# Moving the mixer's stores of x2 and out_rows from the SP queue to the Pool queue

A Trainium2 kernel in raw Bass, reviewed for correctness before it was run.

## The reference

~~~python
import numpy as np
import jax
import jax.numpy as jnp
def _softmax(x, axis=-1):
    return jax.nn.softmax(x, axis=axis)
def _gelu(x):
    return jax.nn.gelu(x, approximate=True)
def _silu(x):
    return jax.nn.silu(x)
def _sigmoid(x):
    return jax.nn.sigmoid(x)
def _layernorm(x, axis=-1, eps=1e-05):
    m = jnp.mean(x, axis=axis, keepdims=True)
    v = jnp.var(x, axis=axis, keepdims=True)
    return (x - m) / jnp.sqrt(v + eps)
def _scatter_add(tgt, idx, src, axis=0):
    return tgt.at[idx].add(src)
def _segment_sum(src, seg, n):
    return jax.ops.segment_sum(src, seg, n)
kernel_name = 'mk_macaron_d1_jaxref_r2_28ac6e'
def setup_inputs(seed: int=0):
    np.random.seed(seed)
    _w = jnp.asarray
    def _L0_attn_setup():
        import jax, jax.numpy as jnp
        import numpy as np
        D_MODEL = 512
        D_STATE = 64
        EXPAND = 2
        D_INNER = D_MODEL * EXPAND
        DT_RANK = 32
        B, L = (4, 2048)
        key = jax.random.key(seed)
        ks = jax.random.split(key, 8)
        s = lambda fan_in: 1.0 / np.sqrt(fan_in)
        return {'x': jax.random.normal(ks[0], (B, L, D_MODEL), dtype=jnp.float32), 'W_in': jax.random.uniform(ks[1], (2 * D_INNER, D_MODEL), minval=-s(D_MODEL), maxval=s(D_MODEL)), 'conv_w': jax.random.uniform(ks[2], (D_INNER, 1, 4), minval=-s(4), maxval=s(4)), 'conv_b': jax.random.uniform(ks[3], (D_INNER,), minval=-s(4), maxval=s(4)), 'W_x': jax.random.uniform(ks[4], (DT_RANK + 2 * D_STATE, D_INNER), minval=-s(D_INNER), maxval=s(D_INNER)), 'W_dt': jax.random.uniform(ks[5], (D_INNER, DT_RANK), minval=-s(DT_RANK), maxval=s(DT_RANK)), 'b_dt': jax.random.uniform(ks[6], (D_INNER,), minval=-s(DT_RANK), maxval=s(DT_RANK)), 'W_out': jax.random.uniform(ks[7], (D_MODEL, D_INNER), minval=-s(D_INNER), maxval=s(D_INNER))}
    _L0_attn_in = _L0_attn_setup()
    def _L0_ffn_setup():
        import jax, jax.numpy as jnp
        import numpy as np
        NUM_EXPERTS = 64
        TOP_K = 8
        HIDDEN = 512
        INTER = 384
        BATCH, SEQ = (1, 512)
        CAPACITY = 128
        def _moe_forward(hidden_states, gate_w, w_gate, w_up, w_down):
            B, S, H = hidden_states.shape
            x = hidden_states.reshape(-1, H)
            T = x.shape[0]
            logits = (x @ gate_w.T).astype(jnp.float32)
            probs = jax.nn.softmax(logits, axis=-1)
            topk_p, topk_i = jax.lax.top_k(probs, TOP_K)
            topk_p = topk_p / jnp.sum(topk_p, axis=-1, keepdims=True)
            flat_e = topk_i.reshape(-1)
            onehot = jax.nn.one_hot(flat_e, NUM_EXPERTS, dtype=jnp.int32)
            pos_all = jnp.cumsum(onehot, axis=0) - 1
            pos = jnp.take_along_axis(pos_all, flat_e[:, None], axis=1)[:, 0]
            x_rep = jnp.repeat(x, TOP_K, axis=0)
            dispatch = jnp.zeros((NUM_EXPERTS, CAPACITY, H), x.dtype)
            dispatch = dispatch.at[flat_e, pos].set(x_rep, mode='drop')
            g = jax.nn.silu(jnp.einsum('ech,eih->eci', dispatch, w_gate))
            u = jnp.einsum('ech,eih->eci', dispatch, w_up)
            y = jnp.einsum('eci,ehi->ech', g * u, w_down)
            valid = pos < CAPACITY
            y_tok = y[flat_e, jnp.minimum(pos, CAPACITY - 1)]
            w = (topk_p.reshape(-1) * valid.astype(topk_p.dtype)).astype(x.dtype)
            out = (y_tok * w[:, None]).reshape(T, TOP_K, H).sum(axis=1)
            return out.reshape(B, S, H)
        key = jax.random.key(seed)
        k1, k2, k3, k4, k5 = jax.random.split(key, 5)
        scale = 0.02
        return {'hidden_states': jax.random.normal(k1, (BATCH, SEQ, HIDDEN), dtype=jnp.float32), 'gate_w': jax.random.normal(k2, (NUM_EXPERTS, HIDDEN), dtype=jnp.float32) * scale, 'w_gate': jax.random.normal(k3, (NUM_EXPERTS, INTER, HIDDEN), dtype=jnp.float32) * scale, 'w_up': jax.random.normal(k4, (NUM_EXPERTS, INTER, HIDDEN), dtype=jnp.float32) * scale, 'w_down': jax.random.normal(k5, (NUM_EXPERTS, HIDDEN, INTER), dtype=jnp.float32) * scale}
    _L0_ffn_in = _L0_ffn_setup()
    _d = {'L0_attn_x': _L0_attn_in['x'], 'L0_attn_W_in': _L0_attn_in['W_in'], 'L0_attn_conv_w': _L0_attn_in['conv_w'], 'L0_attn_conv_b': _L0_attn_in['conv_b'], 'L0_attn_W_x': _L0_attn_in['W_x'], 'L0_attn_W_dt': _L0_attn_in['W_dt'], 'L0_attn_b_dt': _L0_attn_in['b_dt'], 'L0_attn_W_out': _L0_attn_in['W_out'], 'L0_ffn_gate_w': _L0_ffn_in['gate_w'], 'L0_ffn_w_gate': _L0_ffn_in['w_gate'], 'L0_ffn_w_up': _L0_ffn_in['w_up'], 'L0_ffn_w_down': _L0_ffn_in['w_down']}
    _x0 = _d['L0_attn_x']
    _d['L0_attn_x'] = jax.random.normal(jax.random.fold_in(jax.random.key(seed), 1), (2, 4096, 512), dtype=_x0.dtype)
    del _x0
    return _d
def reference(L0_attn_x, L0_attn_W_in, L0_attn_conv_w, L0_attn_conv_b, L0_attn_W_x, L0_attn_W_dt, L0_attn_b_dt, L0_attn_W_out, L0_ffn_gate_w, L0_ffn_w_gate, L0_ffn_w_up, L0_ffn_w_down):
    def _L0_attn_ref(x, W_in, conv_w, conv_b, W_x, W_dt, b_dt, W_out):
        import jax, jax.numpy as jnp
        import numpy as np
        D_MODEL = 512
        D_STATE = 64
        EXPAND = 2
        D_INNER = D_MODEL * EXPAND
        DT_RANK = 32
        B, L = (4, 2048)
        Bsz, Lseq, _ = x.shape
        d_inner = W_in.shape[0] // 2
        shortcut = x
        xz = jnp.einsum('bld,ed->ble', x, W_in)
        xs, z = (xz[..., :d_inner], xz[..., d_inner:])
        xc = jax.lax.conv_general_dilated(xs.transpose(0, 2, 1), conv_w, (1,), [(3, 0)], dimension_numbers=('NCH', 'OIH', 'NCH'), feature_group_count=d_inner)
        xc = jax.nn.silu(xc + conv_b[None, :, None]).transpose(0, 2, 1)
        xp = jnp.einsum('ble,fe->blf', xc, W_x)
        dt = xp[..., :DT_RANK]
        a = jax.nn.softplus(jnp.einsum('blr,er->ble', dt, W_dt) + b_dt)
        y = xc * a
        out = jnp.einsum('ble,de->bld', y * jax.nn.silu(z), W_out)
        return out + shortcut
    def _L0_ffn_ref(hidden_states, gate_w, w_gate, w_up, w_down):
        import jax, jax.numpy as jnp
        import numpy as np
        NUM_EXPERTS = 64
        TOP_K = 8
        HIDDEN = 512
        INTER = 384
        BATCH, SEQ = (1, 512)
        CAPACITY = 128
        def _moe_forward(hidden_states, gate_w, w_gate, w_up, w_down):
            B, S, H = hidden_states.shape
            x = hidden_states.reshape(-1, H)
            T = x.shape[0]
            logits = (x @ gate_w.T).astype(jnp.float32)
            probs = jax.nn.softmax(logits, axis=-1)
            topk_p, topk_i = jax.lax.top_k(probs, TOP_K)
            topk_p = topk_p / jnp.sum(topk_p, axis=-1, keepdims=True)
            flat_e = topk_i.reshape(-1)
            onehot = jax.nn.one_hot(flat_e, NUM_EXPERTS, dtype=jnp.int32)
            pos_all = jnp.cumsum(onehot, axis=0) - 1
            pos = jnp.take_along_axis(pos_all, flat_e[:, None], axis=1)[:, 0]
            x_rep = jnp.repeat(x, TOP_K, axis=0)
            dispatch = jnp.zeros((NUM_EXPERTS, CAPACITY, H), x.dtype)
            dispatch = dispatch.at[flat_e, pos].set(x_rep, mode='drop')
            g = jax.nn.silu(jnp.einsum('ech,eih->eci', dispatch, w_gate))
            u = jnp.einsum('ech,eih->eci', dispatch, w_up)
            y = jnp.einsum('eci,ehi->ech', g * u, w_down)
            valid = pos < CAPACITY
            y_tok = y[flat_e, jnp.minimum(pos, CAPACITY - 1)]
            w = (topk_p.reshape(-1) * valid.astype(topk_p.dtype)).astype(x.dtype)
            out = (y_tok * w[:, None]).reshape(T, TOP_K, H).sum(axis=1)
            return out.reshape(B, S, H)
        return _moe_forward(hidden_states, gate_w, w_gate, w_up, w_down)
    x = L0_attn_x
    x = x + 0.5 * _L0_ffn_ref(_layernorm(x, axis=-1), L0_ffn_gate_w, L0_ffn_w_gate, L0_ffn_w_up, L0_ffn_w_down)
    x = x + _L0_attn_ref(_layernorm(x, axis=-1), L0_attn_W_in, L0_attn_conv_w, L0_attn_conv_b, L0_attn_W_x, L0_attn_W_dt, L0_attn_b_dt, L0_attn_W_out)
    x = x + 0.5 * _L0_ffn_ref(_layernorm(x, axis=-1), L0_ffn_gate_w, L0_ffn_w_gate, L0_ffn_w_up, L0_ffn_w_down)
    return x
_drawn_inputs = setup_inputs
def setup_inputs(seed=0):
    import zlib
    import numpy as np
    out = dict(_drawn_inputs(seed))
    spreads = {}
    factors = {'L0_attn_W_in': 3.644,
     'L0_attn_conv_w': 4.483,
     'L0_attn_conv_b': 5.594,
     'L0_attn_W_x': 8.0,
     'L0_attn_W_dt': 8.0,
     'L0_attn_b_dt': 48.508,
     'L0_attn_W_out': 3.426,
     'L0_ffn_gate_w': 8.0,
     'L0_ffn_w_gate': 8.0,
     'L0_ffn_w_up': 8.0,
     'L0_ffn_w_down': 8.0}
    for name, (base, spread) in spreads.items():
        noise = np.random.default_rng([zlib.crc32(name.encode()), seed]).standard_normal(out[name].shape)
        drawn = base * np.exp(spread * noise) if base else spread * noise
        out[name] = jnp.asarray(drawn.astype(out[name].dtype))
    for name, factor in factors.items():
        out[name] = (out[name] * factor).astype(out[name].dtype)
    return out
~~~

## The kernel before

This version passed the check below.

Parts that the change does not touch are left out, as marked.

~~~python
from contextlib import ExitStack
import concourse.bass as bass
from concourse import mybir
F32 = mybir.dt.float32
F32R = mybir.dt.float32r
BF16 = mybir.dt.bfloat16
I32 = mybir.dt.int32
U8 = mybir.dt.uint8
ALU = mybir.AluOpType
ACT = mybir.ActivationFunctionType
AX = mybir.AxisListType
P = 128
GT = 4
GW = GT * P
TOP_K = 8
CAP = 128
EPS = 1e-5
NEG = -3.0e38
SOFTPLUS_CAP = 40.0
def wait(eng, sem, value):
    if not isinstance(value, int) or value > 0:
        eng.wait_ge(sem, value)
def run_passes(eng, n, body):
# ... lines 24 to 27 left out
    if n > 1:
        body(n - 1)
def known(step):
    return isinstance(step, int)
def row_stats(dve, src, stats, mv):
# ... lines 33 to 85 left out
def build_program(nc, x, moe_w, gate_t, w_in, w_out, w_x, w_dt, conv_w, conv_b, b_dt, out):
    B, L, D = x.shape
    T = B * L
    E = gate_t.shape[2]
    KD = D // P
    MC = w_out.shape[1]
    DI = MC * P
    R = w_dt.shape[0]
    IN = (moe_w.shape[2] // (2 * KD + D // P)) if D == 512 else 0
    KI = IN // P
    NG = L // GW
    STEPS = B * NG
    TAPS = conv_w.shape[2]
    PAST = TAPS - 1
    assert B == 2 and E == 64 and 4 * R == P and GT * E <= 512 and D == 512
    assert moe_w.shape[2] == 2 * KD * IN + KI * D
    x_rows = x.rearrange("b l d -> (b l) d")
    out_rows = out.rearrange("b l d -> (b l) d")
    x1 = nc.dram_tensor("x1", [T, D], F32, kind="Internal").ap()
    x2 = nc.dram_tensor("x2", [T, D], F32, kind="Internal").ap()
    tab1 = nc.dram_tensor("tab1", [T, E + 2], F32, kind="Internal").ap()
    tab2 = nc.dram_tensor("tab2", [T, E + 2], F32, kind="Internal").ap()
    def group(rows, b, i):
        g = rows.rearrange("(b g j p) n -> b g p j n", b=B, j=GT, p=P)
        if known(i):
            return g[b, i]
        return g[b, bass.ds(i, 1)].rearrange("g p j n -> p (g j) n")
    with ExitStack() as top:
        def top_sb(name, shape, dt):
            return top.enter_context(nc.sbuf_tensor(name, shape, dt))
# ... lines 116 to 121 left out
        constants(nc, ident, ident_b, minus_half, gate_sb, gate_t)
        first_routing(nc, top, x_rows, x1, tab1, group, NG, KD, E, D, ident, ident_b, minus_half, gate_sb, chosen_by)
        find_slots(nc, T, L, E, ident, chosen_by, slot_token, "a")
        experts(nc, x_rows, tab1, x1, moe_w, T, E, D, KD, IN, KI, ident, slot_token, "a")
        mixer(nc, x1, x2, out_rows, tab2, group, NG, KD, MC, R, PAST, E, D, L, w_in, w_out, w_x, w_dt,
              conv_w, conv_b, b_dt, ident, ident_b, minus_half, gate_sb, chosen_by)
        find_slots(nc, T, L, E, ident, chosen_by, slot_token, "b")
        experts(nc, x2, tab2, out_rows, moe_w, T, E, D, KD, IN, KI, ident, slot_token, "b")
def constants(nc, ident, ident_b, minus_half, gate_sb, gate_t):
    with ExitStack() as ctx:
        made = ctx.enter_context(nc.semaphore("ident_made"))
        loaded = ctx.enter_context(nc.semaphore("gate_loaded"))
# ... lines 134 to 148 left out
def first_routing(nc, top, x_rows, x1, tab1, group, NG, KD, E, D, ident, ident_b, minus_half, gate_sb, chosen_by):
    with ExitStack() as ctx:
        def sb(name, shape, dt):
            return ctx.enter_context(nc.sbuf_tensor("r_" + name, shape, dt))
        def psum(name):
            return ctx.enter_context(nc.psum_tensor("r_" + name, [P, 512], F32))
        def sem(name):
            return ctx.enter_context(nc.semaphore("r_" + name))
        X = [sb(f"x{b}", [P, GT, D], F32) for b in range(2)]
        XN = [sb(f"xn{b}", [P, GT, D], F32) for b in range(2)]
        XT = [sb(f"xt{b}", [P, KD, GW], F32) for b in range(2)]
# ... lines 160 to 181 left out
        def _(sp):
            for b in range(2):
                sp.dma_start(X[b][:, :, :], group(x_rows, b, 0)).then_inc(x_in[b], 16)
            sp.dma_start(x1.rearrange("(p r) d -> p (r d)", p=P),
                         x_rows.rearrange("(p r) d -> p (r d)", p=P)).then_inc(x1_filled, 16)
            def load_next(i):
                for b in range(2):
                    sp.wait_ge(xn_made, i * 2 + b + 1)
                    sp.dma_start(X[b][:, :, :], group(x_rows, b, i + 1)).then_inc(x_in[b], 16)
            run_passes(sp, NG - 1, load_next)
            sp.wait_ge(x1_filled, 16)
# ... lines 193 to 252 left out
        def _(pool):
            def one_pass(i):
# ... lines 255 to 257 left out
                for b in range(2):
                    pool.wait_ge(table_made, i * 2 + b + 1)
                    pool.dma_start(group(tab1, b, i), rt[b].table[:, :, :]).then_inc(table_out[b], 16)
            run_passes(pool, NG, one_pass)
            for b in range(2):
# ... lines 263 to 274 left out
def find_slots(nc, T, L, E, ident, chosen_by, slot_token, tag):
    with ExitStack() as ctx:
        def sb(name, shape, dt):
            return ctx.enter_context(nc.sbuf_tensor(f"f{tag}_{name}", shape, dt))
        def sem(name):
            return ctx.enter_context(nc.semaphore(f"f{tag}_{name}"))
# ... lines 281 to 286 left out
        turned_ps = ctx.enter_context(nc.psum_tensor(f"f{tag}_turned", [P, E], F32))
# ... lines 288 to 325 left out
def experts(nc, src, table, dst, moe_w, T, E, D, KD, IN, KI, ident, slot_token, tag):
    RING = 4
    EW = moe_w.shape[2]
    GU = KD * IN
    with ExitStack() as ctx:
        def sb(name, shape, dt):
            return ctx.enter_context(nc.sbuf_tensor(f"m{tag}_{name}", shape, dt))
        def psum(name, n):
            return ctx.enter_context(nc.psum_tensor(f"m{tag}_{name}", [P, n], F32))
        def sem(name):
            return ctx.enter_context(nc.semaphore(f"m{tag}_{name}"))
        W = [sb(f"w{k}", [P, EW], F32) for k in range(RING)]
        XG = [sb(f"xg{k}", [P, D], F32) for k in range(RING)]
# ... lines 339 to 343 left out
        XN = [sb(f"xn{k}", [P, D], F32) for k in range(2)]
        XT = [sb(f"xt{k}", [P, KD, P], F32) for k in range(2)]
# ... lines 346 to 381 left out
        def beyond(e):
            return known(e) and e >= E
        @block.sync
        def _(sp):
            def part(e, at, n):
                rows = moe_w[e] if known(e) else moe_w[bass.ds(e, 1)].rearrange("a p n -> p (a n)")
                return rows[:, at:at + n]
            def body(i, k, e):
# ... lines 390 to 522 left out
def mixer(nc, x1, x2, out_rows, tab2, group, NG, KD, MC, R, PAST, E, D, L, w_in, w_out, w_x, w_dt,
          conv_w, conv_b, b_dt, ident, ident_b, minus_half, gate_sb, chosen_by):
    STEPS = 2 * NG
    DI = MC * P
    with ExitStack() as ctx:
        def sb(name, shape, dt):
            return ctx.enter_context(nc.sbuf_tensor("c_" + name, shape, dt))
        def psum(name):
            return ctx.enter_context(nc.psum_tensor("c_" + name, [P, GW], F32))
        def sem(name):
            return ctx.enter_context(nc.semaphore("c_" + name))
# ... lines 534 to 543 left out
        X = [sb(f"x{b}", [P, GT, D], F32) for b in range(2)]
        XN = sb("xn", [P, GT, D], F32)
# ... lines 546 to 551 left out
        xs = [sb(f"xs{k}", [P, PAST + GW], F32) for k in range(2)]
        temp = [sb(f"temp{k}", [P, GW], F32) for k in range(2)]
        silu_z = [sb(f"silu_z{k}", [P, GW], F32) for k in range(2)]
        dt_parts = sb("dt_parts", [P, GW], F32R)
        past = [sb(f"past{b}", [P, MC, PAST], F32) for b in range(2)]
        stats = sb("stats", [P, GT, 6], F32)
        mv, mv2 = (sb(f"mv{n}", [P, GT, 3], F32) for n in (1, 2))
        rstd, rstd2 = (sb(f"rstd{n}", [P, GT], F32) for n in (1, 2))
        router = Router(sb, "rt_", E)
        with ExitStack() as prep:
            landed = [prep.enter_context(nc.semaphore(f"p_landed{k}")) for k in range(2)]
            small_in = prep.enter_context(nc.semaphore("p_small_in"))
            hi_made = prep.enter_context(nc.semaphore("p_hi_made"))
            lo_made = prep.enter_context(nc.semaphore("p_lo_made"))
            block = prep.enter_context(nc.Block())
            stage = [X[k][:, :, :].rearrange("p j d -> p (j d)") for k in range(2)]
            flat = "p k n -> p (k n)"
            half = MC // 2
            assert 2 * DI == GT * D and half * D == GT * D and MC * P <= GT * D and DI <= GT * D
            pieces = [(w_in[:, k, :], w_in_hi[:, k, :], w_in_lo[:, k, :]) for k in range(KD)]
            pieces += [(w_out[:, h * half:(h + 1) * half, :].rearrange(flat),
                        w_out_hi[:, h * half:(h + 1) * half, :].rearrange(flat),
                        w_out_lo[:, h * half:(h + 1) * half, :].rearrange(flat)) for h in range(2)]
            N = len(pieces)
            @block.sync
            def _(sp):
                for n, (src, _, _) in enumerate(pieces):
                    wait(sp, lo_made, n - 1)
                    sp.dma_start(stage[n % 2], src).then_inc(landed[n % 2], 16)
                sp.wait_ge(lo_made, N)
                for c in range(4):
                    dst = stage[0][:, 0:MC * P].rearrange("p (m c r) -> p m c r", m=MC, c=4)
                    sp.dma_start(dst[:, :, c, :], w_x).then_inc(landed[0], 16)
                    sp.dma_start(stage[1][c * R:(c + 1) * R, 0:DI], w_dt).then_inc(landed[1], 16)
                for dst, src in ((taps, conv_w), (conv_bias, conv_b), (dt_bias, b_dt)):
                    sp.dma_start(dst[:], src).then_inc(small_in, 16)
                sp.wait_ge(small_in, 48)
            def last_landed(eng):
                eng.wait_ge(landed[0], 16 * (N // 2 + 4))
                eng.wait_ge(landed[1], 16 * (N // 2 + 4))
            @block.scalar
            def _(act):
                for n, (_, hi, _) in enumerate(pieces):
                    act.wait_ge(landed[n % 2], 16 * (n // 2 + 1))
                    act.activation(hi, stage[n % 2], ACT.Copy).then_inc(hi_made, 1)
                last_landed(act)
                act.activation(w_x_hi[:, :, :].rearrange(flat), stage[0][:, 0:MC * P], ACT.Copy)\
                   .then_inc(hi_made, 1)
                act.activation(w_dt_parts[:, :], stage[1][:, 0:DI], ACT.Copy).then_inc(hi_made, 1)
            @block.vector
            def _(dve):
                for b in range(2):
                    dve.memset(past[b][:, :, :], 0.0)
                for n, (_, hi, lo) in enumerate(pieces):
                    dve.wait_ge(hi_made, n + 1)
                    dve.tensor_tensor(lo, stage[n % 2], hi, ALU.subtract).then_inc(lo_made, 1)
                dve.wait_ge(hi_made, N + 2)
                dve.tensor_tensor(w_x_lo[:, :, :].rearrange(flat), stage[0][:, 0:MC * P],
                                  w_x_hi[:, :, :].rearrange(flat), ALU.subtract)
                low = slice(2 * R, 4 * R)
                dve.tensor_tensor(w_dt_parts[low, :], stage[1][low, 0:DI], w_dt_parts[low, :],
                                  ALU.subtract)
        chunk_ps = [psum(f"chunk{k}") for k in range(2)]
        dt_ps = psum("dt")
        turn_ps = psum("turn")
        out_ps = [psum(f"out{j}") for j in range(GT)]
        x_in = [sem(f"x_in{b}") for b in range(2)]
        var_made = sem("var_made")
        rstd_made = sem("rstd_made")
        xn_made = sem("xn_made")
        res_made = sem("res_made")
        turned = sem("turned")
        xt_hi_made = sem("xt_hi_made")
        xt_made = sem("xt_made")
        xs_done = sem("xs_done")
        xs_read = sem("xs_read")
        past_in = sem("past_in")
        conv_made = sem("conv_made")
        xc_hi_made = sem("xc_hi_made")
        xc_made = sem("xc_made")
        xp_done = sem("xp_done")
        dt_hi_made = sem("dt_hi_made")
        dt_made = sem("dt_made")
        z_done = sem("z_done")
        z_read = sem("z_read")
        gate_made = sem("gate_made")
        v_done = sem("v_done")
        v_capped = sem("v_capped")
        exp_done = sem("exp_done")
        log_done = sem("log_done")
        v_read = sem("v_read")
        y_made = sem("y_made")
        y_hi_made = sem("y_hi_made")
        y_parts_made = sem("y_parts_made")
        out_done = sem("out_done")
        x2_made = sem("x2_made")
        x2_out = sem("x2_out")
        var2_made = sem("var2_made")
        rstd2_made = sem("rstd2_made")
        xn2_made = sem("xn2_made")
        turned2 = sem("turned2")
        x2t_made = sem("x2t_made")
        logits_done = sem("logits_done")
        logits_read = sem("logits_read")
        chosen_made = sem("chosen_made")
        chosen_turned = sem("chosen_turned")
        chosen_read = sem("chosen_read")
        exps_made = sem("exps_made")
        table_made = sem("table_made")
        table_out = sem("table_out")
        block = ctx.enter_context(nc.Block())
        def each(eng, body):
            def one_pass(i):
                for b in range(2):
                    body(i * 2 + b, i, b)
            run_passes(eng, NG, one_pass)
            body(STEPS, NG, 0)
        def first(s):
            return known(s) and s == 0
        def over(s):
            return known(s) and s >= STEPS
        def before(i, b):
            return (i, 0) if b == 1 else (i - 1, 1)
        @block.sync
        def _(sp):
            sp.dma_start(X[0][:, :, :], group(x1, 0, 0)).then_inc(x_in[0], 16)
            sp.dma_start(X[1][:, :, :], group(x1, 1, 0)).then_inc(x_in[1], 16)
            def body(s, i, b):
                if not first(s):
                    pi, pb = before(i, b)
                    if not known(pi):
                        pi = sp.snap(pi)
                    sp.wait_ge(x2_made, s)
                    sp.dma_start(group(x2, pb, pi), X[pb][:, :, :]).then_inc(x2_out, 16)
                    sp.dma_start(group(out_rows, pb, pi), X[pb][:, :, :]).then_inc(x2_out, 16)
                    sp.wait_ge(x2_out, s * 32)
                    if not over(s + 1):
                        sp.wait_ge(xn2_made, s)
                        sp.dma_start(X[pb][:, :, :], group(x1, pb, pi + 1)).then_inc(x_in[pb], 16)
                    sp.wait_ge(table_made, s)
                    sp.dma_start(group(tab2, pb, pi), router.table[:, :, :]).then_inc(table_out, 16)
            each(sp, body)
            sp.wait_ge(table_out, 16 * STEPS)
        def norm1(dve, s, i, b):
            dve.wait_ge(x_in[b], i * 16 + 16)
            row_stats(dve, X[b], stats, mv).then_inc(var_made, 1)
            dve.drain()
            dve.wait_ge(rstd_made, s + 1)
            normalise(dve, X[b], XN, mv, rstd).then_inc(xn_made, 1)
        def low_xt(dve, s, k):
            dve.wait_ge(xt_hi_made, s * KD + k + 1)
            dve.tensor_tensor(xt_lo[:, k, :], turn_ps[:, :], xt_hi[:, k, :], ALU.subtract)\
               .then_inc(xt_made, 1)
        @block.vector
        def _(dve):
            norm1(dve, 0, 0, 0)
            for k in range(KD):
                low_xt(dve, 0, k)
            def take_past(c, m, b):
                wait(dve, conv_made, c - 1)
                dve.tensor_copy(xs[m % 2][:, 0:PAST], past[b][:, m, :]).then_inc(past_in, 1)
            def low_xc(c, m):
                dve.wait_ge(xc_hi_made, c + 1)
                dve.tensor_tensor(half_lo[m % 2][:, :], gated[:, m, :], half_hi[m % 2][:, :],
                                  ALU.subtract).then_inc(xc_made, 1)
            def softplus(v, m):
                t = temp[m % 2][:, :]
                dve.wait_ge(log_done, v + 1)
                dve.scalar_tensor_tensor(out=t, in0=chunk_ps[m % 2][:, :], scalar=dt_bias[:, m:m + 1],
                                         in1=t, op0=ALU.add, op1=ALU.max).then_inc(v_read, 1)
                dve.wait_ge(v_read, v + 1)
                dve.wait_ge(gate_made, v + 1)
                dve.tensor_tensor(gated[:, m, :], gated[:, m, :], t, ALU.mult).then_inc(y_made, 1)
            def body(s, i, b):
                pi, pb = before(i, b)
                if not first(s):
                    dve.wait_ge(out_done, s * MC)
                    for j in range(GT):
                        last = dve.tensor_tensor(X[pb][:, j, :], X[pb][:, j, :], out_ps[j][:, :], ALU.add)
                    last.then_inc(x2_made, 1)
                    dve.drain()
                    if not over(s):
                        wait(dve, turned, s * KD + KD)
                    row_stats(dve, X[pb], stats, mv2).then_inc(var2_made, 1)
                    dve.drain()
                    dve.wait_ge(rstd2_made, s)
                    normalise(dve, X[pb], XN, mv2, rstd2).then_inc(xn2_made, 1)
                if not over(s):
                    take_past(s * MC, 0, b)
                    for m in range(MC):
                        c = s * MC + m
                        t = temp[m % 2][:, :]
                        dve.wait_ge(xs_read, c + 1)
                        if m + 1 < MC:
                            take_past(c + 1, m + 1, b)
                        dve.wait_ge(past_in, c + 1)
                        for tap in range(PAST):
                            conv = dve.scalar_tensor_tensor(
                                out=t, in0=xs[m % 2][:, tap:tap + GW], scalar=taps[:, m, tap:tap + 1],
                                in1=t, op0=ALU.mult, op1=ALU.add)
                            if tap < PAST - 1:
                                dve.drain()
                        conv.then_inc(conv_made, 1)
                        if m >= 1:
                            low_xc(c - 1, m - 1)
                    low_xc(s * MC + MC - 1, MC - 1)
                if not first(s):
                    dve.wait_ge(logits_done, s)
                    dve.tensor_copy(router.flat(router.logits), turn_ps[:, 0:GT * E])\
                       .then_inc(logits_read, 1)
                    dve.drain()
                    router.pick(dve, E).then_inc(chosen_made, 1)
                if not over(s):
                    dve.wait_ge(dt_hi_made, s + 1)
                    for c in (1, 3):
                        rows = slice(c * R, (c + 1) * R)
                        low = dve.tensor_tensor(dt_parts[rows, :], dt_ps[rows, :], dt_parts[rows, :],
                                                ALU.subtract)
                    low.then_inc(dt_made, 1)
                if not over(s + 1):
                    if first(s):
                        dve.wait_ge(turned, KD)
                        dve.wait_ge(res_made, 1)
                    norm1(dve, s + 1, *((i, 1) if b == 0 else (i + 1, 0)))
                if not first(s):
                    dve.wait_ge(chosen_turned, s)
                    h = slice(64 * pb, 64 * pb + 64)
                    dve.tensor_copy(chosen_by[h, bass.ds(pi * GW, GW)], turn_ps[h, :])\
                       .then_inc(chosen_read, 1)
                if not over(s):
                    for m in range(MC):
                        v = s * MC + m
                        dve.wait_ge(v_done, v + 1)
                        wait(dve, y_made, v - 1)
                        dve.tensor_scalar(temp[m % 2][:, :], chunk_ps[m % 2][:, :],
                                          dt_bias[:, m:m + 1], SOFTPLUS_CAP, ALU.add, ALU.min)\
                           .then_inc(v_capped, 1)
                        if m >= 1:
                            softplus(v - 1, m - 1)
                        if not over(s + 1) and m in (1, 3, 4, 5):
                            low_xt(dve, s + 1, (1, 3, 4, 5).index(m))
                    softplus(s * MC + MC - 1, MC - 1)
                if not first(s):
                    dve.wait_ge(exps_made, s)
                    wait(dve, table_out, (s - 1) * 16)
                    router.tabulate(dve, E, mv2, rstd2).then_inc(table_made, 1)
            each(dve, body)
        @block.scalar
        def _(act):
            def high_xt(s, k):
                act.wait_ge(turned, s * KD + k + 1)
                act.activation(xt_hi[:, k, :], turn_ps[:, :], ACT.Copy).then_inc(xt_hi_made, 1)
            def copy_x2t(s, k):
                act.wait_ge(turned2, (s - 1) * KD + k + 1)
                act.activation(x2t[:, k, :], turn_ps[:, :], ACT.Copy).then_inc(x2t_made, 1)
            def silu_xc(c, m):
                act.wait_ge(conv_made, c + 1)
                act.activation(gated[:, m, :], temp[m % 2][:, :], ACT.Silu)
                if m < 2:
                    wait(act, out_done, c - 1)
                else:
                    act.wait_ge(xp_done, c - 1)
                act.activation(half_hi[m % 2][:, :], temp[m % 2][:, :], ACT.Silu)\
                   .then_inc(xc_hi_made, 1)
            def log(v, m):
                act.wait_ge(exp_done, v + 1)
                act.activation(temp[m % 2][:, :], temp[m % 2][:, :], ACT.Ln, bias=1.0)\
                   .then_inc(log_done, 1)
            def high_y(v, m):
                act.wait_ge(y_made, v + 1)
                if m >= 2:
                    act.wait_ge(out_done, v - 1)
                act.activation(half_hi[m % 2][:, :], gated[:, m, :], ACT.Copy).then_inc(y_hi_made, 1)
            for k in range(KD):
                high_xt(0, k)
            def body(s, i, b):
                for m in range(MC):
                    c = s * MC + m
                    if not over(s):
                        act.wait_ge(xs_done, c + 1)
                        wait(act, conv_made, c - 1)
                        act.activation(xs[m % 2][:, PAST:PAST + GW], chunk_ps[m % 2][:, :], ACT.Copy)
                        act.wait_ge(past_in, c + 1)
                        act.activation(past[b][:, m, :], chunk_ps[m % 2][:, GW - PAST:GW], ACT.Copy)
                        if m < 2:
                            wait(act, y_made, c - 1)
                        else:
                            act.wait_ge(xc_hi_made, c - 1)
                        act.activation(temp[m % 2][:, :], chunk_ps[m % 2][:, :], ACT.Identity,
                                       bias=conv_bias[:, m:m + 1], scale=taps[:, m, PAST:PAST + 1])\
                           .then_inc(xs_read, 1)
                        if m >= 1:
                            silu_xc(c - 1, m - 1)
                    if not first(s) and m >= 4:
                        copy_x2t(s, m - 4)
                if not over(s):
                    silu_xc(s * MC + MC - 1, MC - 1)
                    for m in range(MC):
                        c = s * MC + m
                        act.wait_ge(z_done, c + 1)
                        wait(act, gate_made, c - 1)
                        act.activation(silu_z[m % 2][:, :], chunk_ps[m % 2][:, :], ACT.Silu)\
                           .then_inc(z_read, 1)
                        if m == 2:
                            act.wait_ge(xp_done, (s + 1) * MC)
                            act.activation(dt_parts[:, :], dt_ps[:, :], ACT.Copy)\
                               .then_inc(dt_hi_made, 1)
                if not first(s):
                    act.wait_ge(chosen_made, s)
                    act.activation(router.flat(router.expd), router.flat(router.shifted), ACT.Exp)\
                       .then_inc(exps_made, 1)
                if not over(s):
                    for m in range(MC):
                        v = s * MC + m
                        act.wait_ge(v_capped, v + 1)
                        act.activation(temp[m % 2][:, :], temp[m % 2][:, :], ACT.Exp)\
                           .then_inc(exp_done, 1)
                        log(v, m)
                        if m >= 1:
                            high_y(v - 1, m - 1)
                        if not over(s + 1) and m in (1, 3, 4, 5):
                            high_xt(s + 1, (1, 3, 4, 5).index(m))
                    high_y(s * MC + MC - 1, MC - 1)
            each(act, body)
        @block.gpsimd
        def _(pool):
            pool.wait_ge(var_made, 1)
            rstd_of(pool, mv, minus_half, rstd).then_inc(rstd_made, 1)
            pool.wait_ge(xn_made, 1)
            pool.tensor_tensor(X[0][:, :, :], X[0][:, :, :], XN[:, :, :], ALU.add).then_inc(res_made, 1)
            def body(s, i, b):
                if not first(s):
                    pool.wait_ge(var2_made, s)
                    rstd_of(pool, mv2, minus_half, rstd2).then_inc(rstd2_made, 1)
                if over(s):
                    return
                for m in range(MC):
                    c = s * MC + m
                    pool.wait_ge(z_read, c + 1)
                    pool.wait_ge(xc_made, c + 1)
                    pool.tensor_tensor(gated[:, m, :], gated[:, m, :], silu_z[m % 2][:, :], ALU.mult)\
                        .then_inc(gate_made, 1)
                    if m == 4 and not over(s + 1):
                        pool.wait_ge(var_made, s + 2)
                        rstd_of(pool, mv, minus_half, rstd).then_inc(rstd_made, 1)
                if not over(s + 1):
                    pool.wait_ge(xn_made, s + 2)
                    n = 1 - b
                    pool.tensor_tensor(X[n][:, :, :], X[n][:, :, :], XN[:, :, :], ALU.add)\
                        .then_inc(res_made, 1)
                for m in range(MC):
                    v = s * MC + m
                    pool.wait_ge(y_hi_made, v + 1)
                    pool.tensor_tensor(half_lo[m % 2][:, :], gated[:, m, :], half_hi[m % 2][:, :],
                                       ALU.subtract).then_inc(y_parts_made, 1)
            each(pool, body)
        @block.tensor
        def _(pe):
            def three(bank, a, b, start, stop):
                pe.matmul(bank, a[0], b[0], start=start, stop=False)
                pe.matmul(bank, a[0], b[1], start=False, stop=False)
                return pe.matmul(bank, a[1], b[0], start=False, stop=stop)
            def turn(src, k):
                for j in range(GT):
                    mm = pe.transpose(turn_ps[:, j * P:(j + 1) * P], src[:, j, k * P:(k + 1) * P],
                                      ident[:, :])
                return mm
            def turn_xt(s, k):
                if k == 0:
                    pe.wait_ge(xn_made, s + 1)
                    wait(pe, chosen_read, s - 1)
                else:
                    pe.wait_ge(xt_made, s * KD + k)
                turn(XN, k).then_inc(turned, 1)
            def in_proj(m):
                for k in range(KD):
                    cols = slice(m * P, (m + 1) * P)
                    mm = three(chunk_ps[m % 2][:, :], (w_in_hi[:, k, cols], w_in_lo[:, k, cols]),
                               (xt_hi[:, k, :], xt_lo[:, k, :]), k == 0, k == KD - 1)
                return mm
            def x_proj(s, m):
                pe.wait_ge(xc_made, s * MC + m + 1)
                three(dt_ps[:, :], (w_x_hi[:, m, :], w_x_lo[:, m, :]),
                      (half_hi[m % 2][:, :], half_lo[m % 2][:, :]), m == 0, m == MC - 1)\
                    .then_inc(xp_done, 1)
            def out_proj(s, m):
                pe.wait_ge(y_parts_made, s * MC + m + 1)
                if m == 0:
                    wait(pe, x2_made, s)
                for j in range(GT):
                    cols = slice(j * P, (j + 1) * P)
                    mm = three(out_ps[j][:, :], (half_hi[m % 2][:, cols], half_lo[m % 2][:, cols]),
                               (w_out_hi[:, m, :], w_out_lo[:, m, :]), m == 0, m == MC - 1)
                mm.then_inc(out_done, 1)
            for k in range(KD):
                turn_xt(0, k)
            def body(s, i, b):
                pb = before(i, b)[1]
                for m in range(MC):
                    if not over(s):
                        c = s * MC + m
                        if m == 0:
                            pe.wait_ge(xt_made, (s + 1) * KD)
                        if m < 2:
                            wait(pe, v_read, c - 1)
                        else:
                            pe.wait_ge(xs_read, c - 1)
                        in_proj(m).then_inc(xs_done, 1)
                        if m >= 3:
                            x_proj(s, m - 3)
                    if not first(s) and 3 <= m < 3 + KD:
                        if m == 3:
                            pe.wait_ge(xn2_made, s)
                            if over(s):
                                pe.wait_ge(xt_made, s * KD)
                        else:
                            pe.wait_ge(x2t_made, (s - 1) * KD + m - 3)
                        turn(XN, m - 3).then_inc(turned2, 1)
                for m in range(MC):
                    if not over(s):
                        c = s * MC + m
                        if m < 2:
                            pe.wait_ge(xs_read, c + MC - 1)
                        else:
                            pe.wait_ge(z_read, c - 1)
                        in_proj(MC + m).then_inc(z_done, 1)
                        if m < 3:
                            x_proj(s, MC - 3 + m)
                    if not first(s) and m == 0:
                        pe.wait_ge(x2t_made, s * KD)
                        logits(pe, turn_ps, x2t, gate_sb, KD, E).then_inc(logits_done, 1)
                    if not first(s) and m == 5:
                        pe.wait_ge(chosen_made, s)
                        turn_mask(pe, turn_ps, router, ident_b, pb).then_inc(chosen_turned, 1)
                if over(s):
                    return
                for m in range(MC):
                    v = s * MC + m
                    if m == 0:
                        pe.wait_ge(dt_made, s + 1)
                    if m < 2:
                        pe.wait_ge(z_read, v + MC - 1)
                    else:
                        pe.wait_ge(v_read, v - 1)
                    pe.matmul(chunk_ps[m % 2][:, :], w_dt_parts[:, m * P:(m + 1) * P], dt_parts[:, :],
                              start=True, stop=True).then_inc(v_done, 1)
                    if m >= 2:
                        out_proj(s, m - 2)
                    if not over(s + 1) and 1 <= m < 1 + KD:
                        turn_xt(s + 1, m - 1)
                out_proj(s, MC - 2)
                out_proj(s, MC - 1)
            each(pe, body)
def kernel(**inputs):
    import numpy as np
    import concourse.bacc as bacc
    from concourse import mybir as m
    from concourse.bass_utils import run_bass_kernel_spmd
    a = {name.removeprefix("L0_"): np.asarray(value) for name, value in inputs.items()}
    def rows_on_partitions(w):
        return np.ascontiguousarray(w.reshape(-1, P, w.shape[1]).transpose(1, 0, 2))
    E, inner, D = a["ffn_w_gate"].shape
    R = a["attn_W_dt"].shape[1]
    gate_up = np.stack([a["ffn_w_gate"], a["ffn_w_up"]], 1)
    gate_up = gate_up.reshape(E, 2, inner, D // P, P).transpose(0, 4, 1, 3, 2).reshape(E, P, -1)
# ... lines 1017 to 1030 left out
    aps = {name: nc.dram_tensor(name, v.shape, m.dt.from_np(v.dtype), kind="ExternalInput").ap()
           for name, v in arrays.items()}
    shape = arrays["x"].shape
    out = nc.dram_tensor("out", shape, m.dt.float32, kind="ExternalOutput").ap()
# ... lines 1035 to 1038 left out
~~~

## The change

The mixer stores each finished group of rows twice, into `x2` and into `out_rows`. This version issues both stores from GpSimd, right after it computes `rstd2`, so SP is left with loading the next group and storing the routing table. Pool's existing wait on `var2_made` takes the place of SP's wait on `x2_made`. SP still waits on `x2_out` before it loads over the X buffer.

~~~diff
--- before.py
+++ after.py
@@ -678,13 +678,8 @@
             sp.dma_start(X[1][:, :, :], group(x1, 1, 0)).then_inc(x_in[1], 16)
             def body(s, i, b):
                 if not first(s):
                     pi, pb = before(i, b)
-                    if not known(pi):
-                        pi = sp.snap(pi)
-                    sp.wait_ge(x2_made, s)
-                    sp.dma_start(group(x2, pb, pi), X[pb][:, :, :]).then_inc(x2_out, 16)
-                    sp.dma_start(group(out_rows, pb, pi), X[pb][:, :, :]).then_inc(x2_out, 16)
                     sp.wait_ge(x2_out, s * 32)
                     if not over(s + 1):
                         sp.wait_ge(xn2_made, s)
                         sp.dma_start(X[pb][:, :, :], group(x1, pb, pi + 1)).then_inc(x_in[pb], 16)
@@ -882,8 +877,11 @@
             def body(s, i, b):
                 if not first(s):
                     pool.wait_ge(var2_made, s)
                     rstd_of(pool, mv2, minus_half, rstd2).then_inc(rstd2_made, 1)
+                    pi, pb = before(i, b)
+                    pool.dma_start(group(x2, pb, pi), X[pb][:, :, :]).then_inc(x2_out, 16)
+                    pool.dma_start(group(out_rows, pb, pi), X[pb][:, :, :]).then_inc(x2_out, 16)
                 if over(s):
                     return
                 for m in range(MC):
                     c = s * MC + m
~~~

## The check

The check is the build for the chip, then a run in the instruction-level simulator with its race detector on. The run must end, and the outputs must be finite and agree with the reference within bounds. The ways it can end:

A. it passes
B. a data race: two accesses to the same memory (SBUF, PSUM or DRAM) that nothing orders, a PSUM bank conflict among them
C. a semaphore race: a wait that different increments can meet, or an increment or clear that is not ordered with a wait and can change what the wait sees
D. deadlock or hang: instructions wait on each other for ever, whether the build finds the cycle, the simulator stops, or the run times out
E. NaN or inf turns up in an output or on the way
F. wrong values: finite, but they differ from the reference by more than the check allows
G. a read of memory that was never written or still holds another tile's data, or an access out of bounds
H. the build refuses the kernel: no space, an operand or instruction that the hardware rules do not allow, or a check of the builder such as low-precision accumulation
I. the chip stops the program with an error

## The review, before the run

Sizes: L = 4096 and GW = 512, so NG = 8 and STEPS = 16. Bodies run for s = 0..15, then `body(STEPS, NG, 0)` runs as s = 16. Stores happen at s = 1..16.

**Source data of the stores.** DVE adds `out_ps` into `X[pb]`, increments `x2_made`, drains, and then `row_stats(...)` increments `var2_made`. Pool's `pool.wait_ge(var2_made, s)` therefore implies that the sums are complete. Dropping the wait on `x2_made` is safe.

**Reuse of X.** The next writer of `X[pb]` is SP's load, behind `sp.wait_ge(x2_out, s * 32)` and `xn2_made`. Pool's residual add into the same buffer (n = 1 - b = pb) waits for `xn_made` at s + 2. That follows norm1 of s + 1, and so follows the load. Safe.

**Indices.** `before(i, b)` gives the same pair as before, and s = 16 gives (7, 1). The stores stand above Pool's `if over(s): return`, so the last group is written. Dropping `snap` leaves `i - 1` as an expression. DVE already uses `pi * GW` in that form, and Pool already issues DMAs with a loop index in `first_routing`.

**Counts and end.** There are 16 steps of 32 increments, 512 in all. SP's final wait is 16 * 32 = 512, so both tensors have landed before the block ends.

**Deadlock.** `var2_made` at s needs `out_done` at s * MC, which needs every `y_parts_made` of step s - 1. Pool has already issued those instructions. No new cycle appears.

**Build.** The stores are fp32 to fp32 over 128 partitions, from a queue that already stores tables with the same row structure. Nothing looks illegal.

**Semaphore `x2_out`: the place that deserves the least trust.** SP used to issue the stores of step s + 1 after its own wait for step s, so program order kept each 32 increments apart. Now Pool increments while SP waits. Pool never waits on `x2_out`, so something else must hold the stores of s + 1 behind SP's wait for s.

- For s = 1..14 a chain exists. SP passes `x2_out >= 32*s` and loads `X[pb]`, which increments `x_in[pb]`. DVE's `norm1(dve, s + 1, ...)` waits for exactly that load. DVE then reaches body(s + 1) and increments `var2_made`, and Pool issues the next stores. Ordered.
- For s = 15, `over(s + 1)` is true. SP does not load, and DVE skips norm1 of step 16, so the chain is gone.
- The table gives no substitute. At s = 15, tabulate waits for `table_out >= 14 * 16`, a store SP issued before its wait for 480. The wait for 15 * 16 is in body(16), after `var2_made` reaches 16.

Pool can therefore issue the two stores of s = 16 with nothing recording that the stores of s = 15 finished. SP's wait at s = 15 is for 480. Starting from 448, it can be met by both stores of s = 15, or by one of those and one of s = 16.

The Trainium skill's page "DMA: Bandwidth & Descriptors" says DMAs through one queue do not complete in order, and asks for one semaphore per in-flight slot. Sharing the Pool queue is therefore no excuse. The kernel's `x_in[b]` and `landed[n % 2]` respect this.

No bytes are damaged, since SP overwrites no X buffer after the wait for 480 and the wait for 512 covers everything. In simulated time the stores of s = 15 are probably long finished. A detector that judges by ordering should still report the wait. It would pass only if the detector treats DMAs of one queue as completing in order.

**Numerics.** The arithmetic is unchanged.

A 0.27, B 0.06, C 0.59, D 0.02, E 0.01, F 0.01, G 0.01, H 0.03, I 0.00

Forecast: C

## The result

The version failed with a semaphore race.

~~~text
SemaphoreRace: Pool (I-5350) increments semaphore 192:c_x2_out from 480 to 496 and is not ordered after SP (I-2279)'s wait for it >= 480, which can be met by Pool (I-5306) (incremented it to 464), Pool (I-5307) (incremented it to 480) and also by Pool (I-5307) (incremented it to 480) and this update: on hardware the wait may pass after either.
~~~

## The repair

A later version passed the same check. Against the failing version:

~~~diff
--- before.py
+++ after.py
@@ -639,19 +639,19 @@
         v_capped = sem("v_capped")
         exp_done = sem("exp_done")
         log_done = sem("log_done")
         v_read = sem("v_read")
         y_made = sem("y_made")
         y_hi_made = sem("y_hi_made")
         y_parts_made = sem("y_parts_made")
         out_done = sem("out_done")
         x2_made = sem("x2_made")
-        x2_out = sem("x2_out")
+        x2_out = [sem(f"x2_out{b}") for b in range(2)]
         var2_made = sem("var2_made")
         rstd2_made = sem("rstd2_made")
         xn2_made = sem("xn2_made")
         turned2 = sem("turned2")
         x2t_made = sem("x2t_made")
         logits_done = sem("logits_done")
         logits_read = sem("logits_read")
         chosen_made = sem("chosen_made")
         chosen_turned = sem("chosen_turned")
@@ -673,19 +673,19 @@
         def before(i, b):
             return (i, 0) if b == 1 else (i - 1, 1)
         @block.sync
         def _(sp):
             sp.dma_start(X[0][:, :, :], group(x1, 0, 0)).then_inc(x_in[0], 16)
             sp.dma_start(X[1][:, :, :], group(x1, 1, 0)).then_inc(x_in[1], 16)
             def body(s, i, b):
                 if not first(s):
                     pi, pb = before(i, b)
-                    sp.wait_ge(x2_out, s * 32)
+                    sp.wait_ge(x2_out[pb], pi * 32 + 32)
                     if not over(s + 1):
                         sp.wait_ge(xn2_made, s)
                         sp.dma_start(X[pb][:, :, :], group(x1, pb, pi + 1)).then_inc(x_in[pb], 16)
                     sp.wait_ge(table_made, s)
                     sp.dma_start(group(tab2, pb, pi), router.table[:, :, :]).then_inc(table_out, 16)
             each(sp, body)
             sp.wait_ge(table_out, 16 * STEPS)
         def norm1(dve, s, i, b):
             dve.wait_ge(x_in[b], i * 16 + 16)
@@ -873,20 +873,20 @@
             pool.wait_ge(var_made, 1)
             rstd_of(pool, mv, minus_half, rstd).then_inc(rstd_made, 1)
             pool.wait_ge(xn_made, 1)
             pool.tensor_tensor(X[0][:, :, :], X[0][:, :, :], XN[:, :, :], ALU.add).then_inc(res_made, 1)
             def body(s, i, b):
                 if not first(s):
                     pool.wait_ge(var2_made, s)
                     rstd_of(pool, mv2, minus_half, rstd2).then_inc(rstd2_made, 1)
                     pi, pb = before(i, b)
-                    pool.dma_start(group(x2, pb, pi), X[pb][:, :, :]).then_inc(x2_out, 16)
-                    pool.dma_start(group(out_rows, pb, pi), X[pb][:, :, :]).then_inc(x2_out, 16)
+                    pool.dma_start(group(x2, pb, pi), X[pb][:, :, :]).then_inc(x2_out[pb], 16)
+                    pool.dma_start(group(out_rows, pb, pi), X[pb][:, :, :]).then_inc(x2_out[pb], 16)
                 if over(s):
                     return
                 for m in range(MC):
                     c = s * MC + m
                     pool.wait_ge(z_read, c + 1)
                     pool.wait_ge(xc_made, c + 1)
                     pool.tensor_tensor(gated[:, m, :], gated[:, m, :], silu_z[m % 2][:, :], ALU.mult)\
                         .then_inc(gate_made, 1)
                     if m == 4 and not over(s + 1):
~~~

## Why

The fault is one semaphore, `x2_out`, counted across steps, whose increments moved to an engine that never waits on it. Pool now issues `pool.dma_start(group(x2, pb, pi), X[pb][:, :, :]).then_inc(x2_out, 16)` and the matching store to `out_rows`. Of the uses of `x2_out`, SP keeps only `sp.wait_ge(x2_out, s * 32)`.

In the version before, SP issued both stores and then waited for them in the same body. Program order on SP put each step's two increments after the wait for the step before. That order was never written down as a wait, so it vanished when the stores changed engine.

For most steps another chain replaces it. SP passes its wait, loads `X[pb]` and raises `x_in[pb]`. DVE's `norm1(dve, s + 1, ...)` waits for that load, then raises `var2_made` in its next body, and Pool's next stores wait for `var2_made`. This holds for s = 1 to 14.

At s = 15, with STEPS = 16, `if not over(s + 1):` is false. SP loads nothing and DVE skips `norm1`. Nothing that leads to `var2_made` reaching 16 comes after SP's wait.

The message's numbers fit this step. Each step adds 32, so fourteen steps give 448. The two stores of s = 15 are I-5306 (to 464) and I-5307 (to 480), and SP's wait for 480 is 15 * 32. I-5350, from 480 to 496, is the first store of s = 16.

The tool counts a second way to 480: I-5307 together with I-5350, with I-5306 still in flight. So it does not take two DMAs of one queue to complete in issue order.

The repair makes `x2_out` a pair, raises `x2_out[pb]` in both stores, and waits with `sp.wait_ge(x2_out[pb], pi * 32 + 32)`. At s = 15 the group is (pi, pb) = (7, 0), and SP waits for `x2_out[0]` to reach 256. The stores of s = 16 belong to (7, 1) and raise `x2_out[1]`, so they cannot meet that wait. No later store touches `x2_out[0]`.

Within one semaphore of the pair, the next increments come two steps later. The last such case is s = 14, where SP waits for `x2_out[1]` to reach 224 and the next increments come at s = 16. SP still loads at s = 14, because `over(15)` is false, so the `x_in` chain orders them. The same chain covers every earlier step.

This is a cure. Each wait now stands for the two stores it names. The final waits, 256 on each semaphore, still cover all 32 stores before the block ends. Every line of the repair belongs to this change.

The evidence does not settle whether a smaller repair would pass, such as a Pool wait on `x2_out` before its stores (not run). The message's numbers do show that SP's wait for 480 did not pass early in simulated time: I-5306 and I-5307 had taken `x2_out` to 480 before I-5350 incremented it.

## On a chip

The early pass is possible on a chip, since the Trainium skill's page "DMA: Bandwidth & Descriptors" says that DMAs on one queue need not complete in order and that two in flight on one semaphore can fill each other's count. In this kernel it would do no visible harm: by the code, SP loads over no X buffer after the wait for 480, and the wait for 512 can only be met when every store has landed. No chip run is shown.

## The review in hindsight

The review was right in both letter and place. The deciding step was to follow the ordering chain through the last trips instead of stopping at a typical one: "For s = 15, `over(s + 1)` is true. SP does not load, and DVE skips norm1 of step 16, so the chain is gone."

It then closed the remaining candidate, `table_out`, by counting: the wait in body(15) is for 14 * 16, a store that SP issued before its wait for 480. Its prediction that 480 could be met by "one of those and one of s = 16" is what the tool reported.

A point it left open was whether the detector treats DMAs of one queue as completing in order. The message answers that it does not. No real flaw stands out.

## What to carry to other kernels

When a DMA moves to another engine, look for orderings that came only from the old engine issuing it and then waiting for it. For a semaphore counted across trips, ask at each wait what holds back the next increment. Ask it again for the peeled last trips, where an `if not over(...)` may remove the load that closed the chain. Sharing one queue does not order completions, so give each buffer in flight its own semaphore, and still check what holds back the next increment of that semaphore when the buffer is used again.
